# A change to a kernel

A Trainium2 kernel in raw Bass. Each change is traced through the code before it is run; then its result is given, and at the end why.

## The inputs

From the reference program:

~~~python
kernel_name = 'mk_xattn_seq_d4_seqx_r8_c7eb1f'
~~~

The reference program's inputs, by name, type and shape:

~~~text
x: float32 [4, 256, 256]
ctx_2048: float32 [4, 256, 256]
mask_BxS2_ik0: int32 [4, 256]
mask_1x1xSxS2_fc1: float32 [1, 1, 256, 256]
mask_Bx1xSxS2_ff1: float32 [4, 1, 256, 256]
mask_Bx1xSxS2_ff0: float32 [4, 1, 256, 256]
L0_xattn_q_w: float32 [256, 256]
L0_xattn_q_b: float32 [256]
L0_xattn_kv_w: float32 [256, 512]
L0_xattn_kv_b: float32 [512]
L0_xattn_out_w: float32 [256, 256]
L0_xattn_out_b: float32 [256]
L0_xattn_postnorm_w: float32 [256]
L0_xattn_mlp_w1: float32 [256, 1024]
L0_xattn_mlp_b1: float32 [1024]
L0_xattn_mlp_w2: float32 [1024, 256]
L0_xattn_mlp_b2: float32 [256]
L1_xattn_ln1_scale: float32 [256]
L1_xattn_ln1_offset: float32 [256]
L1_xattn_wq1: float32 [256, 2048]
L1_xattn_bq1: float32 [2048]
L1_xattn_wk1: float32 [256, 2048]
L1_xattn_bk1: float32 [2048]
L1_xattn_wv1: float32 [256, 2048]
L1_xattn_bv1: float32 [2048]
L1_xattn_wo1: float32 [2048, 256]
L1_xattn_bo1: float32 [256]
L1_xattn_bias_k1: float32 [1, 1, 16, 128]
L1_xattn_bias_v1: float32 [1, 1, 16, 128]
L1_xattn_ln2_scale: float32 [256]
L1_xattn_ln2_offset: float32 [256]
L1_xattn_wq2: float32 [256, 2048]
L1_xattn_bq2: float32 [2048]
L1_xattn_wk2: float32 [256, 2048]
L1_xattn_bk2: float32 [2048]
L1_xattn_wv2: float32 [256, 2048]
L1_xattn_bv2: float32 [2048]
L1_xattn_wo2: float32 [2048, 256]
L1_xattn_bo2: float32 [256]
L1_xattn_bias_k2: float32 [1, 1, 16, 128]
L1_xattn_bias_v2: float32 [1, 1, 16, 128]
L1_xattn_ln_mlp_scale: float32 [256]
L1_xattn_ln_mlp_offset: float32 [256]
L1_xattn_w_fc1: float32 [256, 1024]
L1_xattn_b_fc1: float32 [1024]
L1_xattn_w_fc2: float32 [1024, 256]
L1_xattn_b_fc2: float32 [256]
L2_xattn_ln1_s: float32 [256]
L2_xattn_ln1_b: float32 [256]
L2_xattn_w_qkv: float32 [256, 768]
L2_xattn_b_qkv: float32 [768]
L2_xattn_w_ao: float32 [256, 256]
L2_xattn_b_ao: float32 [256]
L2_xattn_ln2_s: float32 [256]
L2_xattn_ln2_b: float32 [256]
L2_xattn_w_q: float32 [256, 256]
L2_xattn_b_q: float32 [256]
L2_xattn_w_kv: float32 [256, 512]
L2_xattn_b_kv: float32 [512]
L2_xattn_w_co: float32 [256, 256]
L2_xattn_b_co: float32 [256]
L2_xattn_ln3_s: float32 [256]
L2_xattn_ln3_b: float32 [256]
L2_xattn_w1: float32 [256, 1024]
L2_xattn_b1: float32 [1024]
L2_xattn_w2: float32 [1024, 256]
L2_xattn_b2: float32 [256]
L3_xattn_Wq: float32 [256, 256]
L3_xattn_bq: float32 [256]
L3_xattn_Wk: float32 [256, 64]
L3_xattn_bk: float32 [64]
L3_xattn_Wv: float32 [256, 64]
L3_xattn_bv: float32 [64]
L3_xattn_Wo: float32 [256, 256]
L3_xattn_bo: float32 [256]
L3_xattn_gamma: float32 [256]
L3_xattn_beta: float32 [256]
~~~

## The kernel

This version passes the check below. Parts that the changes do not touch are left out, as marked.

~~~python
from contextlib import ExitStack
import concourse.bass as bass
from concourse import mybir
ALU = mybir.AluOpType
# ... lines 5 to 10 stand in the diff
T = 256
D = 256
KT = D // P
# ... lines 14 to 19 stand in the diff
PROBS = 4
BIG = -1.0e30
LOWEST = -3.0e38
KQ_BANK = [2, 2, 3, 2]
V_BANK = [3, 4]
G1, H1 = 4, 4
K1 = T + 1
# ... lines 27 to 33 stand in the diff
NCOL = sum(WIDTHS.values())
class Tally:
    def __init__(self, base, per):
        self.base, self.per = {n: base.get(n, 1) for n in per}, per
    def at(self, name, turn, k=0):
        return turn * self.per[name] + (self.base[name] + k)
    def since(self, name, turn, k):
# ... lines 41 to 47 stand in the diff
    small("2", scale=0.25, vrow="v2", orow="o2s", w=1, self_kv=True),
# ... lines 49 to 55 stand in the diff
    with ctx:
        def sb(name, shape, dt=F32):
            return ctx.enter_context(nc.sbuf_tensor(name, shape, dt))
        sems = {}
        def sem(name):
            if name not in sems:
                sems[name] = ctx.enter_context(nc.semaphore(name))
            return sems[name]
        bank = [ctx.enter_context(nc.psum_tensor(f"bank{i}", [P, 512], F32)) for i in range(8)]
        x_rows = sb("x_rows", [P, B * QT, D])
# ... lines 66 to 76 stand in the diff
        g_qkv = sb("g_qkv", [P, 3, KT, H1 * P])
        g_o = sb("g_o", [P, H1, D])
        g_bv = sb("g_bv", [P, H1 * P])
        g_key_v = sb("g_key_v", [P, H1, G1 * H1])
        kvT = sb("kvT", [P, KT, 2 * T])
# ... lines 82 to 90 stand in the diff
        oT = sb("oT", [P, 8, T])
        stats = sb("stats", [P, PROBS, 2, QT])
        sums = sb("sums", [P, 2, QT, QUAD])
        recips = sb("recips", [P, 2, QT * QUAD, SLOT])
# ... lines 95 to 108 stand in the diff
        bn = sb("bn", [P, QT, 6])
        mv_b = sb("mv_b", [P, QT, 2])
        mv = sb("mv", [P, B * QT, 2])
        ms = sb("ms", [P, B * QT])
        rstd = sb("rstd", [P, B * QT])
        def col(name, i):
            return cols[:, COL_AT[name] + i:COL_AT[name] + i + 1]
        def row(name):
            return rows[:, ROWS.index(name), :]
        def row2(name):
            return rows[:, ROWS.index(name):ROWS.index(name) + 1, :].to_broadcast([P, QT, D])
        base = {}
        def stage(turns, per):
            t = Tally(base, per)
# ... lines 123 to 134 stand in the diff
            n, turned, final = int(kind != "raw"), int(kind != "last"), int(kind == "last")
            st = stage(1, dict(l_bn=B * n, l_aggr=B * n, l_mv=B * n, l_ms=int(kind == "rms"), l_eps=n, l_rstd=n,
                               l_z=B * n, l_t=B * turned, l_h=B // 2 * turned, l_hv=B // 2 * turned,
                               l_out=B * final, l_store=16 * B * final))
            st.per |= dict(l_bn=n, l_aggr=n, l_mv=n)
            return st
        def mlp_stage():
            return stage(B, dict(m_h=FT, m_gelu=FT, m_y=1, m_resid=1, m_out=1))
        def wide_stage():
            return stage(G1 * B, dict(b_loaded=16, b_proj=6, b_kq=4, b_v=2, b_scores=2 * H1, b_rmax=2 * H1, b_negmax=H1,
                                      b_exp=2 * H1, b_recip=H1, b_probs=H1, b_t=H1, b_tout=H1, b_pv=H1,
                                      b_oout=H1, b_y=1, b_yout=1))
        def group_stage():
            return stage(G1, dict(c_qkv=16, c_bv=16, c_o=32, c_key=1, c_keyout=1))
        def key_stage():
            return stage(1, dict(d_t=2, d_tout=1, d_tvout=1, d_y=B, d_yout=B))
# ... lines 151 to 154 left out
        for j in (1, 2):
            S[f"l1{j}"] = norm_stage("ln")
            S[f"g1{j}"] = group_stage()
            S[f"b1{j}"] = wide_stage()
# ... lines 159 to 170 left out
        def end(st, name, turns=B):
            return S[st].base[name] + turns * S[st].per[name]
        block = ctx.enter_context(nc.Block())
        @block.sync
        def _(sp):
            def load(dst, src, name):
                sp.dma_start(dst, src).then_inc(sem(name), 16)
            load(ident[:, :], a["ident"], "s_const")
            load(marks["m16"][:, :], a["m16"], "s_const")
            load(marks["m8"][:, :], a["m8"], "s_const")
            load(cols[:, :], a["cols"], "s_const")
            load(hT[:, :, :, :], a["xT"].rearrange("b p k t -> p b k t"), "s_const")
            load(w_qkv[0][:, :, :, :], a["w_0"], "s_w0")
            load(w_o[0][:, :, :], a["wo_0"], "s_w0")
            load(rows[:, :, :].rearrange("p r d -> p (r d)"), a["rows"].to_broadcast([P, len(ROWS) * D]), "s_const")
            load(x_rows[:, :, :], a["x"], "s_const")
            for name in sorted(base):
                sp.sem_inc(sem(name), 1)
            def mlp_weights(n):
                load(w_m1[:, :, :], a[f"w1_{n}"], "s_wm")
                load(w_m2[:, :, :], a[f"w2_{n}"], "s_wm")
            def small_loads(c):
                st = S["a" + c["name"]]
                with sp.Fori(0, B) as b:
                    sp.wait_ge(sem("a_proj"), st.at("a_proj", b))
                    load(kvT[:, :, 0:T], hT[:, b, :, :] if "self_kv" in c else a["ctxT"][b], "a_loaded")
                    if c["name"] == "0":
                        load(kvT[:, :, T:2 * T], a["xT"][b], "a_loaded")
                        sp.wait_ge(sem("a_mask"), st.at("a_mask", b))
                        load(mask_i[:, :], a["mask"][b].to_broadcast([P, T]), "a_maskin")
                    elif c["name"] != "2":
                        sp.wait_ge(sem("a_max"), st.at("a_max", b))
# ... lines 203 to 205 left out
            sp.wait_ge(sem("a_proj"), end("a0", "a_proj"))
            for j in (1, 2):
                gs, bs = S[f"g1{j}"], S[f"b1{j}"]
                with sp.Fori(0, G1) as g:
                    sp.wait_ge(sem("b_proj"), bs.at("b_proj", g * B))
                    load(g_qkv[:, :, :, :], a[f"g{j}"][g], "c_qkv")
                    load(kvT[:, :, 0:T], a["ctxT"][0], "b_loaded")
                    sp.wait_ge(sem("b_v"), bs.at("b_v", g * B))
                    load(g_bv[:, :], a[f"gbv{j}"][g].to_broadcast([P, H1 * P]), "c_bv")
                    sp.wait_ge(sem("c_key"), gs.at("c_key", g))
                    load(g_o[:, :, :], a[f"go{j}"][g], "c_o")
                    load(g_key_v[:, :, :], a[f"gkey{j}"][g], "c_o")
                    with sp.Fori(1, B) as b:
                        sp.wait_ge(sem("b_proj"), bs.at("b_proj", g * B + b))
                        load(kvT[:, :, 0:T], a["ctxT"][b], "b_loaded")
                if j == 1:
                    sp.wait_ge(sem("m_y"), end("m0", "m_y"))
                    mlp_weights(1)
                    load(w_qkv[1][:, :, :, :], a["w_2"], "s_w1")
                    load(w_o[1][:, 0:4, :], a["wo_2"], "s_w1")
                    sp.wait_ge(sem("a_y"), end("a0", "a_y"))
                    load(w_qkv[0][:, :, :, :], a["w_2c"], "s_w0")
                    load(w_o[0][:, :, :], a["wo_2c"], "s_w0")
            sp.wait_ge(sem("a_max"), end("a0", "a_max"))
            load(mask_m[:, :], a["mask_2"], "s_m2")
            sp.wait_ge(sem("l_h"), end("l21", "l_h", 1))
            sp.wait_ge(sem("l_hv"), end("l21", "l_hv", 1))
            small_loads(SMALL[1])
            sp.wait_ge(sem("m_y"), end("m1", "m_y"))
            mlp_weights(2)
            sp.wait_ge(sem("a_y"), end("a2", "a_y"))
            load(w_qkv[1][:, :, :, :], a["w_3"], "s_w1")
# ... lines 238 to 240 left out
            for b in range(B):
                sp.wait_ge(sem("l_out"), S["l3"].at("l_out", 0, b + 1))
                sp.dma_start(a["out"][b], z[:, b * QT:(b + 1) * QT, :]).then_inc(sem("l_store"), 16)
            sp.wait_ge(sem("l_store"), end("l3", "l_store", 1))
        @block.tensor
        def _(pe):
            mm = nc.tensor.matmul
            def norm(name, src=z):
                st = S[name]
                for b in range(B):
                    if src is z:
                        pe.wait_ge(sem("l_z"), st.at("l_z", 0, b + 1))
                    for q in range(QT):
                        for k in range(KT):
                            last = nc.tensor.transpose(bank[b][:, k * T + q * P:k * T + (q + 1) * P],
                                                       src[:, b * QT + q, k * P:(k + 1) * P], ident[:, :])
# ... lines 257 to 259 left out
            def attention(c, wn):
                st = S["a" + c["name"]]
                w, wo = w_qkv[c["w"]], w_o[c["w"]]
                nh, nkv = c["heads"], c["kv"]
                vw = c["vheads"] * c["dh"]
# ... lines 265 to 290 stand in the diff
                    for t in range(nkv):
# ... lines 292 to 305 stand in the diff
                        if h >= lag:
                            free = "a_masked" if c["kinds"] == "mult" else "a_max"
# ... lines 308 to 320 stand in the diff
                                last = nc.tensor.transpose(tb[:, t % 2 * T + q * P:t % 2 * T + (q + 1) * P],
                                                           probs[:, h % PROBS, q, t * P:(t + 1) * P], ident[:, :])
                        last.then_inc(sem("a_t"), 1)
                    def outputs(g):
                        pe.wait_ge(sem("a_tout"), st.at("a_tout", b, QUAD * (g + 1)))
                        pe.wait_ge(sem("a_oout"), st.since("a_oout", b, g))
                        if g == 0:
                            pe.wait_ge(sem("a_vout"), st.at("a_vout", b, nkv))
                        for t in range(nkv):
                            for j in range(QUAD):
                                h = QUAD * g + j
                                last = mm(bank[6][SLOT * j:SLOT * (j + 1), 0:T],
                                          v_sb[:, t, c["head"](h)[3], :], pT[:, h % 6, t, :],
                                          start=(t == 0), stop=(t == nkv - 1), skip_group_check=True)
                        pe.wait_ge(sem("a_recip"), st.at("a_recip", b, g + 1))
                        for q in range(QT):
                            r = recips[:, g % 2, q * QUAD:(q + 1) * QUAD, :].rearrange("p j s -> p (j s)")
                            last = nc.tensor.transpose(bank[6][:, T + q * P:T + (q + 1) * P], r, ident[:, :])
                        last.then_inc(sem("a_pv"), 1)
                    ng = nh // QUAD
                    def project(g, q):
                        pe.wait_ge(sem("a_oout"), st.at("a_oout", b, g + 1))
                        if g == 0 and q == 1:
                            pe.wait_ge(sem("a_max"), st.at("a_max", b, nh))
                        return mm(bank[[7, 3][q]][:, 0:D], oT[:, g, q * P:(q + 1) * P], wo[:, g, :],
                                  start=(g == 0), stop=(g == ng - 1))
                    early = [(g, q) for q in range(QT) for g in range(ng - 2)]
                    for i in range(nh + QUAD + 1):
                        if i < nh:
                            scores(i)
                        if LAG <= i < nh + LAG:
                            transposes(i - LAG)
                        if i >= nh:
                            step, n = i - nh, QUAD
                            if i == nh:
# ... lines 356 to 358 left out
                            if i == nh + QUAD:
# ... lines 360 to 362 left out
                        elif i >= 2 * QUAD and i % QUAD == 0:
# ... lines 364 to 385 left out
            def wide(j):
                gs, st = S[f"g1{j}"], S[f"b1{j}"]
                with pe.Fori(0, G1) as g:
                    with pe.Fori(0, B) as b:
# ... lines 390 to 392 left out
                        def kq(h):
# ... lines 394 to 396 left out
                            elif h == 1:
                                pe.wait_ge(sem("b_kq"), st.at("b_kq", u, 1))
                            elif h == 2:
# ... lines 400 to 402 left out
                            for k in range(KT):
                                mm(out[:, 0:T], g_qkv[:, 1, k, h * P:(h + 1) * P], kvT[:, k, 0:T],
                                   start=(k == 0), stop=(k == KT - 1))
                            for k in range(KT):
                                last = mm(out[:, T:2 * T], g_qkv[:, 0, k, h * P:(h + 1) * P], hT[:, b, k, :],
                                          start=(k == 0), stop=(k == KT - 1))
                            last.then_inc(sem("b_proj"), 1)
                        def values(t):
                            if t == 1:
                                pe.wait_ge(sem("b_tout"), st.at("b_tout", u))
                            for k in range(KT):
                                last = mm(bank[V_BANK[t]][:, :], kvT[:, k, t * P:(t + 1) * P], g_qkv[:, 2, k, :],
                                          start=(k == 0), stop=(k == KT - 1))
                            last.then_inc(sem("b_proj"), 1)
                        def scores(h):
                            pe.wait_ge(sem("b_kq"), st.at("b_kq", u, h + 1))
                            for q in range(QT):
                                pe.wait_ge(sem("b_exp"), st.since("b_exp", u, 2 * (h - 1) + q + 1))
                                mm(bank[q][:, 0:K1], qT1[:, h % 2, q * P:(q + 1) * P], kT1[:, h % 2, :],
# ... lines 422 to 431 left out
                            last.then_inc(sem("b_t"), 1)
                        def outputs(h):
                            if h == 0:
                                pe.wait_ge(sem("b_v"), st.at("b_v", u, 2))
# ... lines 436 to 442 stand in the diff
                            pe.wait_ge(sem("b_oout"), st.at("b_oout", u, h + 1))
                            if h == 0:
                                pe.wait_ge(sem("b_yout"), st.at("b_yout", u))
                                pe.wait_ge(sem("c_keyout"), gs.at("c_keyout", g))
                                pe.wait_ge(sem("c_o"), gs.at("c_o", g, 32))
                            for q in range(QT):
                                last = mm(bank[[5, 7][q]][:, 0:D], oT1[:, h, q * P:(q + 1) * P], g_o[:, h, :],
                                          start=(h == 0), stop=(h == H1 - 1))
                            if h == H1 - 1:
# ... lines 452 to 475 left out
                    for h in range(H1):
                        last = mm(bank[7][0:G1 * H1, 0:D], g_key_v[:, h, :], g_o[:, h, :],
                                  start=(h == 0), stop=(h == H1 - 1))
                    last.then_inc(sem("c_key"), 1)
            def learned_key(j):
                st = S[f"d1{j}"]
                pe.wait_ge(sem("c_keyout"), end(f"g1{j}", "c_keyout", G1))
                pe.wait_ge(sem("b_yout"), end(f"b1{j}", "b_yout", G1 * B))
                for q in range(B * QT):
                    last = nc.tensor.transpose(bank[4 + q // B][0:G1 * H1, q % B * P:(q % B + 1) * P],
# ... lines 486 to 488 left out
                for b in range(B):
                    if b == 0:
                        pe.wait_ge(sem("d_tout"), st.at("d_tout", 0, 1))
                    elif b == 2:
                        pe.wait_ge(sem("d_tvout"), st.at("d_tvout", 0, 1))
                    for q in range(QT):
                        last = mm(bank[b][:, q * D:(q + 1) * D], p_keyT[:, (b * QT + q) * P:(b * QT + q + 1) * P],
                                  key_out[:, :], start=True, stop=True)
                    last.then_inc(sem("d_y"), 1)
            pe.wait_ge(sem("s_const"), 112)
            attention(SMALL[0], 32)
            norm("l0")
            mlp(0)
            for j in (1, 2):
                norm(f"l1{j}")
                wide(j)
# ... lines 505 to 517 left out
        def _(act):
            def norm(name, scale=None, offset=None):
                st = S[name]
                for b in range(0, B, 2):
                    act.wait_ge(sem("l_t"), st.at("l_t", 0, b + 1))
                    for k in range(KT):
                        last = nc.scalar.activation(hT[:, b, k, :], bank[b][:, k * T:(k + 1) * T], ACT.Identity,
                                                    bias=col(offset, k) if offset else 0.0,
                                                    scale=col(scale, k) if scale else 1.0)
                    last.then_inc(sem("l_h"), 1)
            def attention(c):
# ... lines 529 to 541 stand in the diff
                            act.wait_ge(sem("a_t"), st.at("a_t", b, h + 1))
                            act.wait_ge(sem("a_pv"), st.since("a_pv", b, (h - 6) // QUAD + 1))
                            for t in range(0, nkv, 2):
                                tb = bank[4 + t // 2] if nkv == 4 else bank[4 + h % 2]
# ... lines 546 to 548 left out
                        if i < nh:
                            act.wait_ge(sem("a_negmax"), st.at("a_negmax", b, i + 1))
                            if i % QUAD == 0:
                                act.wait_ge(sem("a_recip"), st.since("a_recip", b, i // QUAD - 1))
                            for q in range(QT):
                                s = probs[:, i % PROBS, q, 0:nkv * P]
                                last = nc.scalar.activation(s, s, ACT.Exp, bias=stats[:, i % PROBS, 1, q:q + 1],
                                                            scale=c["scale"], accum_out=sums[:, i // QUAD % 2, q, i % QUAD:i % QUAD + 1])
                            last.then_inc(sem("a_exp"), 1)
            def mlp(n, gelu):
                st = S[f"m{n}"]
                with act.Fori(0, B) as b:
                    act.wait_ge(sem("m_y"), st.at("m_y", b))
                    for f in range(FT):
                        act.wait_ge(sem("m_h"), st.at("m_h", b, f + 1))
                        nc.scalar.activation(h1T[:, f, :], bank[f % 4][:, 0:T], gelu,
                                             bias=col(f"b1{n}", f)).then_inc(sem("m_gelu"), 1)
            def wide(j):
                st = S[f"b1{j}"]
                scale = P ** -0.5
                with act.Fori(0, G1) as g:
                    with act.Fori(0, B) as b:
                        u = g * B + b
                        def kq(h):
                            act.wait_ge(sem("b_proj"), st.at("b_proj", u, [1, 4, 5, 6][h]))
                            act.wait_ge(sem("b_scores"), st.since("b_scores", u, 2 * (h - 1)))
                            src = bank[KQ_BANK[h]]
                            nc.scalar.activation(kT1[:, h % 2, 0:T], src[:, 0:T], ACT.Identity,
                                                 bias=cols[:, bass.ds(g * H1 + (COL_AT[f"bk{j}"] + h), 1)])
                            nc.scalar.activation(kT1[:, h % 2, T:K1], cols[:, bass.ds(g * H1 + (COL_AT[f"key{j}"] + h), 1)],
                                                 ACT.Copy)
                            nc.scalar.activation(qT1[:, h % 2, :], src[:, T:2 * T], ACT.Identity,
                                                 bias=cols[:, bass.ds(g * H1 + (COL_AT[f"bq{j}"] + h), 1)])\
                                .then_inc(sem("b_kq"), 1)
                        def exps(h):
                            act.wait_ge(sem("b_t"), st.since("b_t", u, h - 1))
                            act.wait_ge(sem("b_negmax"), st.at("b_negmax", u, h + 1))
                            for q in range(QT):
                                nc.scalar.activation(probs1[:, h % 2, q, :], bank[q][:, 0:K1], ACT.Exp,
                                                     bias=stats1[:, h % 2, 1, q:q + 1], scale=scale,
                                                     accum_out=stats1[:, h % 2, 2, q:q + 1]).then_inc(sem("b_exp"), 1)
# ... lines 590 to 596 stand in the diff
                        kq(1)
                        kq(2)
                        turned(0)
                        exps(1)
# ... lines 601 to 606 left out
            def learned_key(j):
                st = S[f"d1{j}"]
                act.wait_ge(sem("d_t"), st.at("d_t", 0, 1))
                nc.scalar.activation(p_keyT[:, 0:2 * T], bank[4][0:G1 * H1, :], ACT.Copy).then_inc(sem("d_tout"), 1)
# ... lines 611 to 628 left out
        def plain_wait(dve):
            dve.sem_inc(sem("e_step"), 1)
        @block.vector
        def _(dve):
            v = nc.vector
            def row_stats(name, b, src):
                st = S[name]
                plain_wait(dve)
                for q in range(QT):
                    last = v.bn_stats(bn[:, q, :], src[:, b * QT + q, :])
# ... lines 639 to 647 left out
            def rstd_of(name, kind, eps):
# ... lines 649 to 655 left out
                else:
                    v.tensor_scalar(ms[:, :], mv[:, :, 1], eps, None, ALU.add).then_inc(sem("l_eps"), 1)
                dve.wait_ge(sem("l_rstd"), st.at("l_rstd", 0, 1))
            def norm(name, kind, src, eps=0.0, scale=None, offset=None):
                st = S[name]
                if kind != "raw":
                    rstd_of(name, kind, eps)
                    for b in range(B):
                        for q in range(b * QT, (b + 1) * QT):
                            if kind == "rms":
                                last = v.tensor_scalar(z[:, q, :], src[:, q, :], rstd[:, q:q + 1], None, ALU.mult)
                            else:
                                last = v.tensor_scalar(z[:, q, :], src[:, q, :], mv[:, q, 0:1], rstd[:, q:q + 1],
                                                       ALU.subtract, ALU.mult)
                        last.then_inc(sem("l_z"), 1)
                for b in range(1, B, 2):
                    dve.wait_ge(sem("l_t"), st.at("l_t", 0, b + 1))
                    for k in range(KT):
                        turned = bank[b][:, k * T:(k + 1) * T]
                        if offset:
                            last = v.tensor_scalar(hT[:, b, k, :], turned, col(scale, k), col(offset, k),
                                                   ALU.mult, ALU.add)
                        elif scale:
                            last = v.tensor_scalar(hT[:, b, k, :], turned, col(scale, k), None, ALU.mult)
                        else:
                            last = v.tensor_copy(hT[:, b, k, :], turned)
                    last.then_inc(sem("l_hv"), 1)
            def last_norm(name, eps):
                st = S[name]
                rstd_of(name, "ln", eps)
                for b in range(B):
                    for q in range(b * QT, (b + 1) * QT):
                        last = v.scalar_tensor_tensor(z[:, q, :], x_rows[:, q, :], mv[:, q, 0:1], row("gamma"),
                                                      ALU.subtract, ALU.mult)
                    last.then_inc(sem("l_z"), 1)
                    dve.wait_ge(sem("l_z"), st.at("l_z", 0, b + 1))
                    for q in range(b * QT, (b + 1) * QT):
                        last = v.scalar_tensor_tensor(z[:, q, :], z[:, q, :], rstd[:, q:q + 1], row("beta"),
                                                      ALU.mult, ALU.add)
                    last.then_inc(sem("l_out"), 1)
            def attention(c, dst, norm_name):
                st = S["a" + c["name"]]
                nh, nkv, dh = c["heads"], c["kv"], c["dh"]
                v.memset(v_sb[:, :, :, dh:SLOT], 0.0)
                if c["name"] == "0":
                    v.memset(mask_a[:, T:2 * T], 0.0)
                if c["name"] == "2":
                    dve.wait_ge(sem("s_m2"), 16)
# ... lines 704 to 715 stand in the diff
                        ins = v.tensor_scalar(mask_a[:, 0:T], mask_i[:, :], 0.0, BIG, ALU.is_equal, ALU.mult)
                    elif c["kinds"] == "mult":
                        ins = v.tensor_scalar(mask_a[:, :], mask_m[:, :], -1.0, 10000.0 / c["scale"],
                                              ALU.add, ALU.mult)
                    else:
                        ins = v.tensor_scalar(mask_a[:, :], mask_m[:, :], 1.0 / c["scale"], None, ALU.mult)
                    ins.then_inc(sem("a_mask"), 1)
                    for t in range(nkv):
                        if t % 2 == 0:
                            dve.wait_ge(sem("a_proj"), st.at("a_proj", b, st.per["a_proj"] - nkv // 2 + t // 2 + 1))
                        vw = c["vheads"] * dh
                        v.tensor_tensor(
                            v_sb[:, t, 0:c["vheads"], 0:dh],
                            [bank[3], bank[7]][t // 2][:, t % 2 * T:t % 2 * T + vw].rearrange("p (h d) -> p h d", d=dh),
                            row(c["vrow"])[:, 0:vw].rearrange("p (h d) -> p h d", d=dh),
                            ALU.add).then_inc(sem("a_vout"), 1)
                    v.tensor_tensor(ys, xs, row2(c["orow"]), ALU.add).then_inc(sem("a_resid"), 1)
                    def times_mask(h):
                        dve.wait_ge(sem("a_scores"), st.at("a_scores", b, h + 1))
                        if h >= PROBS:
                            dve.wait_ge(sem("a_t"), st.at("a_t", b, h - PROBS + 1))
                        v.tensor_tensor(probs[:, h % PROBS, :, 0:T],
# ... lines 738 to 740 left out
                    def maxima(h):
                        if c["kinds"] == "mult":
                            dve.wait_ge(sem("a_masked"), st.at("a_masked", b, h + 1))
                        else:
                            dve.wait_ge(sem("a_scores"), st.at("a_scores", b, h + 1))
                            if h >= PROBS:
                                dve.wait_ge(sem("a_t"), st.at("a_t", b, h - PROBS + 1))
                        if h == 0:
                            dve.wait_ge(sem("a_mask"), st.at("a_mask", b, 1))
                        plain_wait(dve)
                        for q in range(QT):
                            if nkv == 4:
                                src, add = bank[h % 2 * 2 + q][:, :], mask_a[:, :]
                            else:
                                src, add = bank[h % 4][:, q * T:(q + 1) * T], mask_a[:, q * T:(q + 1) * T]
                            if c["kinds"] == "mult":
                                src = probs[:, h % PROBS, q, 0:T]
                            last = v.tensor_tensor_reduce(probs[:, h % PROBS, q, 0:nkv * P], src, add, 1.0, LOWEST,
# ... lines 759 to 763 left out
                    def invert(g):
                        dve.wait_ge(sem("a_exp"), st.at("a_exp", b, QUAD * (g + 1)))
# ... lines 766 to 768 left out
                        v.tensor_copy(recips[:, g % 2, :, :], recip[:, :, :].rearrange("p q (j o) -> p (q j) o", o=1)
                                      .to_broadcast([P, QT * QUAD, SLOT])).then_inc(sem("a_recip"), 1)
# ... lines 771 to 797 left out
            def mlp(n, norm_name=None):
                st = S[f"m{n}"]
                with dve.Fori(0, B) as b:
                    xs = x_rows[:, bass.ds(b * QT, QT), :]
                    v.tensor_tensor(xs, xs, row2(f"m{n}"), ALU.add).then_inc(sem("m_resid"), 1)
# ... lines 803 to 811 left out
            def wide(j):
# ... lines 813 to 819 left out
                with dve.Fori(0, G1) as g:
                    with dve.Fori(0, B) as b:
                        u = g * B + b
                        def values(t):
# ... lines 824 to 826 left out
                            v.tensor_tensor(v1[:, t, :], bank[V_BANK[t]][:, :], g_bv[:, :], ALU.add).then_inc(sem("b_v"), 1)
# ... lines 828 to 847 left out
                        def outputs(h):
# ... lines 849 to 851 left out
                            v.tensor_copy(oT1[:, h, :], bank[6][:, 0:T]).then_inc(sem("b_oout"), 1)
# ... lines 853 to 867 left out
                        for q in range(QT):
                            xq = x_rows[:, b * QT + q, :]
                            last = v.tensor_tensor(xq, bank[[5, 7][q]][:, 0:D], xq, ALU.add)
                        last.then_inc(sem("b_yout"), 1)
                    dve.wait_ge(sem("c_key"), gs.at("c_key", g, 1))
                    v.tensor_tensor(key_out[:, :], bank[7][0:G1 * H1, 0:D], key_out[:, :],
                                    ALU.add).then_inc(sem("c_keyout"), 1)
            def learned_key(j, norm_name):
                st = S[f"d1{j}"]
                dve.wait_ge(sem("d_t"), st.at("d_t", 0, 2))
                v.tensor_copy(p_keyT[:, 2 * T:4 * T], bank[5][0:G1 * H1, :]).then_inc(sem("d_tvout"), 1)
                for b in range(B):
                    dve.wait_ge(sem("d_y"), st.at("d_y", 0, b + 1))
                    xs = x_rows[:, b * QT:(b + 1) * QT, :]
                    v.tensor_tensor(xs, bank[b][:, :].rearrange("p (q d) -> p q d", q=QT), xs,
                                    ALU.add).then_inc(sem("d_yout"), 1)
# ... lines 884 to 905 left out
        def _(pool):
            nc.gpsimd.memset(half[:, :], -0.5).then_inc(sem("s_half"), 1)
            pool.wait_ge(sem("s_half"), 1)
            def one_head(c):
                st = S["a" + c["name"]]
# ... lines 911 to 921 stand in the diff
                pool.wait_ge(sem("l_eps"), st.at("l_eps", 0, 1))
                nc.gpsimd.tensor_tensor(rstd[:, :], ms[:, :], half[:, :], ALU.pow).then_inc(sem("l_rstd"), 1)
            pool.wait_ge(sem("s_const"), 112)
            one_head(SMALL[0])
# ... lines 926 to 933 left out
def _layouts(i):
    import numpy as np
    def tiles(w):
        return w.reshape(w.shape[0] // P, P, w.shape[1]).transpose(1, 0, 2)
    def turned(x):
# ... lines 939 to 959 stand in the diff
    o["mask_2"] = rows2(np.asarray(i["mask_1x1xSxS2_fc1"]))[0]
    o["mask_2c"] = rows2(np.asarray(i["mask_Bx1xSxS2_ff1"]))
    o["mask_3"] = rows2(np.asarray(i["mask_Bx1xSxS2_ff0"]))
    kv0, kvb0 = L0["kv_w"].reshape(D, D, 2), L0["kv_b"].reshape(D, 2)
    o["w_0"] = qkv(L0["q_w"], kv0[..., 0], kv0[..., 1])
    o["wo_0"] = slots(L0["out_w"], 16)
    wq2, wk2, wv2 = np.split(L2["w_qkv"], 3, 1)
    bq2, bk2, bv2 = np.split(L2["b_qkv"], 3)
    o["w_2"] = qkv(wq2, wk2, wv2)
    o["wo_2"] = slots(L2["w_ao"], 16)
    wkc, wvc = np.split(L2["w_kv"], 2, 1)
    bkc, bvc = np.split(L2["b_kv"], 2)
    o["w_2c"] = qkv(L2["w_q"], wkc, wvc)
# ... lines 973 to 979 stand in the diff
        o[f"w1_{n}"], o[f"w2_{n}"] = tiles(a), tiles(b)
    heads = G1 * H1
    for j in (1, 2):
        g = [tiles(L1[n + str(j)]).reshape(P, KT, G1, H1 * P).transpose(2, 0, 1, 3) for n in ("wq", "wk", "wv")]
        o[f"g{j}"] = np.stack(g, 2)
        o[f"go{j}"] = L1[f"wo{j}"].reshape(G1, H1, P, D).transpose(0, 2, 1, 3)
        o[f"gbv{j}"] = L1[f"bv{j}"].reshape(G1, 1, H1 * P)
        kv = np.zeros((G1, P, H1, heads), np.float32)
        bias_v = L1[f"bias_v{j}"].reshape(G1, H1, P)
        for a in range(G1):
# ... lines 990 to 1003 stand in the diff
                gamma=L3["gamma"], beta=L3["beta"])
    o["rows"] = np.concatenate([rows[n] for n in ROWS]).reshape(1, -1)
    return {n: np.ascontiguousarray(v) for n, v in o.items()}
def kernel(**inputs):
# ... lines 1008 to 1011 left out
    for name, v in _layouts(inputs).items():
        arrays[f"in_{name}"] = v
        a[name] = nc.dram_tensor(f"in_{name}", v.shape, mybir.dt.from_np(v.dtype), kind="ExternalInput").ap()
    a["out"] = nc.dram_tensor("out_dram", (B, P, QT, D), F32, kind="ExternalOutput").ap()
    build(nc, a)
    r = _run(nc, [arrays], core_ids=[0]).results[0]["out_dram"]
    return r.transpose(0, 2, 1, 3).reshape(B, T, D)
~~~

## The check

Each version is built for the chip and then run in the instruction-level simulator with its race detector on. The run must end, and the outputs must be finite and agree with the reference within bounds. A version can fail by a data race, a semaphore race, a deadlock, NaN or inf, wrong values, a read of memory that it has not written, or a refusal by the build. The simulator fills memory that was never written with NaN and refuses most reads of bytes that still belong to an earlier tile.

## Change 1, to the kernel above

~~~diff
--- before.py
+++ after.py
@@ -5,6 +5,7 @@
 ACT = mybir.ActivationFunctionType
 AX = mybir.AxisListType
 F32 = mybir.dt.float32
+F32R = mybir.dt.float32r
 I32 = mybir.dt.int32
 P = 128
 B = 4
@@ -14,6 +15,7 @@
 QT = T // P
 F = 4 * D
 FT = F // P
+HALF = P // 2
 SLOT = 32
 QUAD = P // SLOT
 LAG = 3
@@ -27,7 +29,8 @@
 COLS = ["q0", "k0", "b10", "post", "ln1s", "ln1o", "ln2s", "ln2o", "lnms", "lnmo", "b11",
         "l2s1", "l2b1", "q2", "k2", "l2s2", "l2b2", "q2c", "k2c", "l2s3", "l2b3", "b12", "q3", "k3",
         "bq1", "bk1", "key1", "bq2", "bk2", "key2"]
-WIDTHS = dict.fromkeys(COLS, KT) | dict.fromkeys(["b10", "b11", "b12"], FT) | {"k3": 1} | dict.fromkeys(
+TWICE = ["q0", "k0", "q2", "k2", "q2c", "k2c", "q3", "k3"]
+WIDTHS = dict.fromkeys(COLS, KT) | dict.fromkeys(TWICE, D // HALF) | dict.fromkeys(["b10", "b11", "b12"], FT) | {"k3": 1} | dict.fromkeys(
     ["bq1", "bk1", "key1", "bq2", "bk2", "key2"], G1 * H1)
 ROWS = ["v0", "o0", "m0", "o1", "o2", "m1", "v2", "o2s", "v2c", "o2c", "m2", "v3", "o3", "gamma", "beta"]
 COL_AT = {n: sum(WIDTHS[m] for m in COLS[:i]) for i, n in enumerate(COLS)}
@@ -41,7 +44,7 @@
         return self.at(name, turn, max(k, 0))
 def small(name, **k):
     wide = dict(name=name, heads=16, dh=16, kv=KT, kinds="mult", qcol="q" + name, kcol="k" + name,
-                head=lambda h: (h // 8, h % 8, h // 8, h), ktiles=2, marks="m16", vheads=16)
+                head=lambda h: (h // 4, h % 4, h // 4, h), ktiles=4, marks="m16", vheads=16)
     return wide | k
 SMALL = [
     small("0", kv=4, kinds="add", scale=1.0 / 16, vrow="v0", orow="o0", w=0, first="x"),
@@ -49,7 +52,7 @@
     small("2c", scale=0.25, vrow="v2c", orow="o2c", w=0),
     small("3", heads=32, dh=8, kinds="add", scale=8.0 ** -0.5, vrow="v3", orow="o3", w=1, marks="m8",
           vheads=8, ktiles=1,
-          head=lambda h: (h % 4 // 2, h % 2 * 8 + h // 4, 0, h // 4)),
+          head=lambda h: (h % 4, h // 4, 0, h // 4)),
 ]
 def build(nc, a):
     ctx = ExitStack()
@@ -66,11 +69,11 @@
         y_rows = sb("y_rows", [P, B * QT, D])
         hT = sb("hT", [P, B, KT, T])
         ident = sb("ident", [P, P])
-        marks = {"m16": sb("m16", [P, 8]), "m8": sb("m8", [P, 16])}
+        marks = {"m16": sb("m16", [P, 4]), "m8": sb("m8", [P, 8])}
         cols = sb("cols", [P, NCOL])
         rows = sb("rows", [P, len(ROWS), D])
         half = sb("half", [P, B * QT])
-        w_qkv = [sb(f"w_qkv{i}", [P, 3, KT, D]) for i in range(2)]
+        w_qkv = [sb(f"w_qkv{i}", [P, 5, KT, D]) for i in range(2)]
         w_o = [sb("w_o0", [P, 4, D]), sb("w_o1", [P, 8, D])]
         w_m1 = sb("w_m1", [P, KT, F])
         w_m2 = sb("w_m2", [P, FT, D])
@@ -82,9 +85,9 @@
         mask_i = sb("mask_i", [P, T], I32)
         mask_m = sb("mask_m", [P, QT * T])
         mask_a = sb("mask_a", [P, QT * T])
-        qT = sb("qT", [P, KT, T])
-        q_one = sb("q_one", [P, 4, T])
-        kT = sb("kT", [P, 2, 2 * T])
+        qT = sb("qT", [P, 4, 2, T], F32R)
+        q_one = sb("q_one", [P, 4, 2, T], F32R)
+        kT = sb("kT", [P, 4, 2 * T], F32R)
         v_sb = sb("v_sb", [P, 4, 16, SLOT])
         probs = sb("probs", [P, PROBS, QT, 2 * T])
         pT = sb("pT", [P, 6, 4, T])
@@ -95,14 +98,14 @@
         recip = sb("recip", [P, QT, QUAD])
         recipT = sb("recipT", [P, T])
         kT1 = sb("kT1", [P, 2, K1])
-        qT1 = sb("qT1", [P, 2, T])
-        v1 = sb("v1", [P, QT, H1 * P])
+        qT1 = mask_a[:, :].rearrange("p (a t) -> p a t", a=2)
+        v1 = probs[:, 0, :, :]
         probs1 = sb("probs1", [P, 2, QT, K1])
-        pT1 = sb("pT1", [P, 2, QT, T])
-        oT1 = sb("oT1", [P, H1, T])
+        pT1 = probs[:, 1, :, :]
+        oT1 = probs[:, 2, :, :].rearrange("p a (b t) -> p (a b) t", b=2)
         stats1 = sb("stats1", [P, 2, 4, QT])
         p_key = sb("p_key", [P, B * QT, G1 * H1])
-        p_keyT = sb("p_keyT", [G1 * H1, B * T])
+        p_keyT = probs[0:G1 * H1, 3, :, :].rearrange("p a t -> p (a t)")
         key_out = sb("key_out", [G1 * H1, D])
         h1T = pT[:, 0:2, :, :].rearrange("p a t q -> p (a t) q")
         z = pT[:, 2:4, :, :].rearrange("p a t q -> p (a t) q")
@@ -123,12 +126,18 @@
             for n, v in per.items():
                 base[n] = base.get(n, 1) + turns * v
             return t
+        def k_bank(c, i):
+            if c["kv"] == 4:
+                return bank[[2, 4, 5, 6][i]][:, :]
+            return bank[[2, 4][i // 2]][:, i % 2 * T:(i % 2 + 1) * T]
+        def k_banks(c):
+            return c["ktiles"] * c["kv"] // 4 if c["ktiles"] > 1 else 1
         def small_stage(c):
             nq, nh = c["heads"] // QUAD, c["heads"]
             return stage(B, dict(
                 a_loaded=32 if c["name"] == "0" else 16, a_maskin=0 if c["name"] == "2" else 16,
-                a_mask=1, a_proj=5 if c["kv"] == 4 else 3, a_qout=KT,
-                a_kout=c["ktiles"], a_vout=c["kv"], a_qone=nh, a_scores=nh,
+                a_mask=1, a_proj=2 + k_banks(c) + c["kv"] // 2, a_qhigh=4, a_qlow=4,
+                a_khigh=c["ktiles"], a_klow=c["ktiles"], a_vout=c["kv"], a_qone=nh, a_scores=nh,
                 a_masked=nh if c["kinds"] == "mult" else 0, a_max=nh, a_negmax=nh, a_exp=nh, a_inv=nq, a_recip=nq,
                 a_t=nh, a_tout=nh, a_pv=nq, a_rout=nq, a_oout=nq, a_y=1, a_resid=1, a_yout=1))
         def norm_stage(kind):
@@ -265,26 +274,22 @@
                 pe.wait_ge(sem(f"s_w{c['w']}"), wn)
                 with pe.Fori(0, B) as b:
                     pe.wait_ge(sem("a_max"), st.at("a_max", b))
-                    for i in range(KT):
+                    def twice(out, part, i, x):
                         for k in range(KT):
-                            last = mm(bank[0][:, i * T:(i + 1) * T], w[:, 0, k, i * P:(i + 1) * P],
-                                      hT[:, b, k, :], start=(k == 0), stop=(k == KT - 1))
-                    last.then_inc(sem("a_proj"), 1)
+                            last = mm(out, w[:, 2 * part + i // 2, k, i % 2 * P:(i % 2 + 1) * P], x(k),
+                                      start=(k == 0), stop=(k == KT - 1))
+                        return last
+                    for i in range(4):
+                        last = twice(bank[i // 2][:, i % 2 * T:(i % 2 + 1) * T], 0, i, lambda k: hT[:, b, k, :])
+                        if i % 2:
+                            last.then_inc(sem("a_proj"), 1)
                     if "self_kv" not in c:
                         pe.wait_ge(sem("a_loaded"), st.at("a_loaded", b, st.per["a_loaded"]))
-                    n = 1
                     for i in range(c["ktiles"]):
-                        if nkv == 4:
-                            out = bank[n][:, :]
-                        else:
-                            out = bank[n][:, i * T:(i + 1) * T]
-                        for k in range(KT):
-                            last = mm(out, w[:, 1, k, i * P:(i + 1) * P],
-                                      hT[:, b, k, :] if "self_kv" in c else kvT[:, k, 0:nkv * P],
-                                      start=(k == 0), stop=(k == KT - 1))
-                        if nkv == 4 or i == c["ktiles"] - 1:
+                        last = twice(k_bank(c, i), 1, i,
+                                     lambda k: hT[:, b, k, :] if "self_kv" in c else kvT[:, k, 0:nkv * P])
+                        if nkv == 4 or i % 2 or c["ktiles"] == 1:
                             last.then_inc(sem("a_proj"), 1)
-                            n += 1
                     if "self_kv" in c:
                         pe.wait_ge(sem("a_loaded"), st.at("a_loaded", b, 16))
                     pe.wait_ge(sem("a_yout"), st.at("a_yout", b))
@@ -292,14 +297,16 @@
                         vb = [bank[3], bank[7]][t // 2]
                         for k in range(KT):
                             last = mm(vb[:, t % 2 * T:t % 2 * T + vw], kvT[:, k, t * P:(t + 1) * P],
-                                      w[:, 2, k, 0:vw], start=(k == 0), stop=(k == KT - 1))
+                                      w[:, 4, k, 0:vw], start=(k == 0), stop=(k == KT - 1))
                         if t % 2:
                             last.then_inc(sem("a_proj"), 1)
                     def scores(h):
                         pe.wait_ge(sem("a_qone"), st.at("a_qone", b, h + 1))
                         kt_ = c["head"](h)[2]
                         if h == 0:
-                            pe.wait_ge(sem("a_kout"), st.at("a_kout", b, st.per["a_kout"]))
+                            pe.wait_ge(sem("a_klow"), st.at("a_klow", b, min(2, c["ktiles"])))
+                        elif c["ktiles"] > 1 and h % QUAD == 0:
+                            pe.wait_ge(sem("a_klow"), st.at("a_klow", b, kt_ + 1))
                         if h == (1 if nkv == 4 else 3):
                             pe.wait_ge(sem("a_vout"), st.at("a_vout", b, 2))
                         lag = 2 if nkv == 4 else 4
@@ -308,13 +315,16 @@
                             pe.wait_ge(sem(free), st.at(free, b, h - lag + 1))
                         for q in range(QT):
                             out = bank[h % 2 * 2 + q][:, :] if nkv == 4 else bank[h % 4][:, q * T:(q + 1) * T]
-                            last = mm(out, q_one[:, h % 4, q * P:(q + 1) * P], kT[:, kt_, 0:nkv * P],
-                                      start=True, stop=True)
+                            for part in range(2):
+                                last = mm(out, q_one[:, h % 4, part, q * P:(q + 1) * P], kT[:, kt_, 0:nkv * P],
+                                          start=(part == 0), stop=(part == 1))
                         last.then_inc(sem("a_scores"), 1)
                     def transposes(h):
                         pe.wait_ge(sem("a_exp"), st.at("a_exp", b, h + 1))
                         lag = 1 if nkv == 4 else 2
                         pe.wait_ge(sem("a_tout"), st.since("a_tout", b, h - lag + 1))
+                        if h == 0:
+                            pe.wait_ge(sem("a_klow"), st.at("a_klow", b, c["ktiles"]))
                         for t in range(nkv):
                             tb = bank[4 + t // 2] if nkv == 4 else bank[4 + h % 2]
                             for q in range(QT):
@@ -436,7 +446,7 @@
                             pe.wait_ge(sem("b_tout"), st.at("b_tout", u, h + 1))
                             pe.wait_ge(sem("b_oout"), st.at("b_oout", u, h))
                             for t in range(QT):
-                                last = mm(bank[6][:, 0:T], v1[:, t, h * P:(h + 1) * P], pT1[:, h % 2, t, :],
+                                last = mm(bank[6][:, 0:T], v1[:, t, h * P:(h + 1) * P], pT1[:, h % 2, t * T:(t + 1) * T],
                                           start=(t == 0), stop=(t == QT - 1))
                             last.then_inc(sem("b_pv"), 1)
                         def project(h):
@@ -529,13 +539,19 @@
                 st = S["a" + c["name"]]
                 nh, nkv = c["heads"], c["kv"]
                 with act.Fori(0, B) as b:
+                    for i in range(4):
+                        if i % 2 == 0:
+                            act.wait_ge(sem("a_proj"), st.at("a_proj", b, i // 2 + 1))
+                        if i == 0:
+                            act.wait_ge(sem("a_qone"), st.at("a_qone", b))
+                        nc.scalar.activation(qT[:, i, 0, :], bank[i // 2][:, i % 2 * T:(i % 2 + 1) * T], ACT.Identity,
+                                             bias=col(c["qcol"], i)).then_inc(sem("a_qhigh"), 1)
                     for i in range(c["ktiles"]):
-                        act.wait_ge(sem("a_proj"), st.at("a_proj", b, 2 + i if nkv == 4 else 2))
+                        act.wait_ge(sem("a_proj"), st.at("a_proj", b, 3 + (i if nkv == 4 else i // 2)))
                         if i == 0:
                             act.wait_ge(sem("a_scores"), st.at("a_scores", b))
-                        src = bank[1 + i][:, :] if nkv == 4 else bank[1][:, i * T:(i + 1) * T]
-                        nc.scalar.activation(kT[:, i, 0:nkv * P], src, ACT.Identity,
-                                             bias=col(c["kcol"], i)).then_inc(sem("a_kout"), 1)
+                        nc.scalar.activation(kT[:, i, 0:nkv * P], k_bank(c, i), ACT.Identity,
+                                             bias=col(c["kcol"], i)).then_inc(sem("a_khigh"), 1)
                     for i in range(nh + LAG):
                         if i >= LAG:
                             h = i - LAG
@@ -590,7 +606,7 @@
                         def turned(h):
                             act.wait_ge(sem("b_t"), st.at("b_t", u, h + 1))
                             act.wait_ge(sem("b_pv"), st.since("b_pv", u, h - 1))
-                            nc.scalar.activation(pT1[:, h % 2, :, :].rearrange("p t q -> p (t q)"), bank[4][:, :],
+                            nc.scalar.activation(pT1[:, h % 2, :], bank[4][:, :],
                                                  ACT.Copy).then_inc(sem("b_tout"), 1)
                         kq(0)
                         exps(0)
@@ -704,12 +720,20 @@
                 with dve.Fori(0, B) as b:
                     xs = x_rows[:, bass.ds(b * QT, QT), :]
                     ys = dst[:, bass.ds(b * QT, QT), :]
-                    dve.wait_ge(sem("a_proj"), st.at("a_proj", b, 1))
-                    for i in range(KT):
-                        if i == 0:
-                            dve.wait_ge(sem("a_qone"), st.at("a_qone", b))
-                        v.tensor_scalar(qT[:, i, :], bank[0][:, i * T:(i + 1) * T], col(c["qcol"], i), None,
-                                        ALU.add).then_inc(sem("a_qout"), 1)
+                    for i in range(4):
+                        if i % 2 == 0:
+                            dve.wait_ge(sem("a_qhigh"), st.at("a_qhigh", b, i + 2))
+                        v.scalar_tensor_tensor(qT[:, i, 1, :], bank[i // 2][:, i % 2 * T:(i % 2 + 1) * T],
+                                               col(c["qcol"], i), qT[:, i, 0, :],
+                                               ALU.add, ALU.subtract).then_inc(sem("a_qlow"), 1)
+                    for i in range(c["ktiles"]):
+                        if nkv == 4 or c["ktiles"] == 1:
+                            dve.wait_ge(sem("a_khigh"), st.at("a_khigh", b, i + 1))
+                        elif i % 2 == 0:
+                            dve.wait_ge(sem("a_khigh"), st.at("a_khigh", b, i + 2))
+                        low = kT[HALF:P, i, 0:nkv * P]
+                        v.scalar_tensor_tensor(low, k_bank(c, i)[HALF:P, :], col(c["kcol"], i)[HALF:P, :], low,
+                                               ALU.add, ALU.subtract).then_inc(sem("a_klow"), 1)
                     if st.per["a_maskin"]:
                         dve.wait_ge(sem("a_maskin"), st.at("a_maskin", b, 16))
                     if c["name"] == "0":
@@ -911,11 +935,12 @@
                 with pool.Fori(0, B) as b:
                     for h in range(c["heads"]):
                         if h == 0:
-                            pool.wait_ge(sem("a_qout"), st.at("a_qout", b, KT))
+                            pool.wait_ge(sem("a_qlow"), st.at("a_qlow", b, 4))
                         pool.wait_ge(sem("a_scores"), st.since("a_scores", b, h - 3))
                         tile, mark, _, _ = c["head"](h)
-                        nc.gpsimd.tensor_tensor(q_one[:, h % 4, :], qT[:, tile, :],
-                                                marks[c["marks"]][:, mark:mark + 1].to_broadcast([P, T]),
+                        nc.gpsimd.tensor_tensor(q_one[:, h % 4, :, :].rearrange("p a t -> p (a t)"),
+                                                qT[:, tile, :, :].rearrange("p a t -> p (a t)"),
+                                                marks[c["marks"]][:, mark:mark + 1].to_broadcast([P, 2 * T]),
                                                 ALU.mult).then_inc(sem("a_qone"), 1)
             def power(name):
                 st = S[name]
@@ -939,21 +964,25 @@
         return x.reshape(B, T, KT, P).transpose(0, 3, 2, 1)
     def vec(v):
         return v.reshape(-1, P).T
+    def vec2(v):
+        return np.tile(v.reshape(-1, HALF).T, (2, 1))
     def slots(wo, dh):
         n = wo.shape[0] // dh
         out = np.zeros((n, SLOT, D), wo.dtype)
         out[:, :dh] = wo.reshape(n, dh, D)
         return tiles(out.reshape(n * SLOT, D))
     def qkv(q, k, v):
-        return np.stack([tiles(q), tiles(k), tiles(v)], 1)
+        doubled = [np.repeat(w.reshape(D, D // HALF, 1, HALF), 2, 2).reshape(D, 2 * D) for w in (q, k)]
+        parts = [w[:, n * D:(n + 1) * D] for w in doubled for n in range(2)] + [v]
+        return np.stack([tiles(w) for w in parts], 1)
     L0, L1, L2, L3 = ({n[9:]: np.asarray(w) for n, w in i.items() if n.startswith(f"L{b}_xattn_")} for b in range(4))
     o = {}
     x, c = np.asarray(i["x"]), np.asarray(i["ctx_2048"])
     o["x"] = x.reshape(B * QT, P, D).transpose(1, 0, 2)
     o["xT"], o["ctxT"] = turned(x), turned(c)
     o["ident"] = np.eye(P, dtype=np.float32)
-    o["m16"] = np.repeat(np.eye(8, dtype=np.float32), 16, 0)
-    o["m8"] = np.repeat(np.eye(16, dtype=np.float32), 8, 0)
+    o["m16"] = np.tile(np.repeat(np.eye(4, dtype=np.float32), 16, 0), (2, 1))
+    o["m8"] = np.tile(np.repeat(np.eye(8, dtype=np.float32), 8, 0), (2, 1))
     o["mask"] = np.asarray(i["mask_BxS2_ik0"]).reshape(B, 1, T)
     def rows2(m):
         return m.reshape(-1, QT, P, T).transpose(0, 2, 1, 3).reshape(-1, P, QT * T)
@@ -973,7 +1002,7 @@
     o["wo_2c"] = slots(L2["w_co"], 16)
     wq3 = L3["Wq"].reshape(D, 8, 4, 8).transpose(0, 2, 1, 3).reshape(D, D)
     bq3 = L3["bq"].reshape(8, 4, 8).transpose(1, 0, 2).reshape(D)
-    wide3 = [np.concatenate([w, w] + [np.zeros_like(w)] * 2, 1) for w in (L3["Wk"], L3["Wv"])]
+    wide3 = [np.concatenate([w] + [np.zeros_like(w)] * 3, 1) for w in (L3["Wk"], L3["Wv"])]
     o["w_3"] = qkv(wq3, *wide3)
     o["wo_3"] = slots(L3["Wo"], 8)
     for n, (a, b) in enumerate(((L0["mlp_w1"], L0["mlp_w2"]), (L1["w_fc1"], L1["w_fc2"]), (L2["w1"], L2["w2"]))):
@@ -990,14 +1019,13 @@
             for b in range(H1):
                 kv[a, :, b, a * H1 + b] = bias_v[a, b]
         o[f"gkey{j}"] = kv
-    bk3 = L3["bk"]
     cols = dict(q0=L0["q_b"], k0=kvb0[:, 0], b10=L0["mlp_b1"], post=L0["postnorm_w"], ln1s=L1["ln1_scale"],
                 ln1o=L1["ln1_offset"], ln2s=L1["ln2_scale"], ln2o=L1["ln2_offset"], lnms=L1["ln_mlp_scale"],
                 lnmo=L1["ln_mlp_offset"], b11=L1["b_fc1"], l2s1=L2["ln1_s"], l2b1=L2["ln1_b"], q2=bq2, k2=bk2,
                 l2s2=L2["ln2_s"], l2b2=L2["ln2_b"], q2c=L2["b_q"], k2c=bkc, l2s3=L2["ln3_s"], l2b3=L2["ln3_b"],
-                b12=L2["b1"], q3=bq3, k3=np.concatenate([bk3, bk3]), bq1=L1["bq1"], bk1=L1["bk1"],
+                b12=L2["b1"], q3=bq3, k3=L3["bk"], bq1=L1["bq1"], bk1=L1["bk1"],
                 key1=L1["bias_k1"], bq2=L1["bq2"], bk2=L1["bk2"], key2=L1["bias_k2"])
-    o["cols"] = np.concatenate([vec(cols[n].reshape(-1)) for n in COLS], 1)
+    o["cols"] = np.concatenate([(vec2 if n in TWICE else vec)(cols[n].reshape(-1)) for n in COLS], 1)
     rows = dict(v0=kvb0[:, 1], o0=L0["out_b"], m0=L0["mlp_b2"], o1=L1["bo1"], o2=L1["bo2"], m1=L1["b_fc2"],
                 v2=bv2, o2s=L2["b_ao"], v2c=bvc, o2c=L2["b_co"], m2=L2["b2"],
                 v3=np.concatenate([L3["bv"], np.zeros(D - 64, np.float32)]), o3=L3["bo"],
~~~

### Trace

1. The hunks in order.
 - Constants: F32R, HALF=64, TWICE widths; `small` gets ktiles=4 and heads `(h // 4, h % 4, h // 4, h)`; layer 3 gets `(h % 4, h // 4, 0, h // 4)`.
 - SBUF: marks shrink; w_qkv has 5 parts; qT, q_one and kT grow and become F32R; qT1 becomes a view of mask_a; v1, pT1, oT1 and p_keyT become views of probs slots 0, 1, 2 and 3.
 - Stage counts: k_bank, k_banks, a_proj, and a_qhigh/a_qlow/a_khigh/a_klow in place of a_qout/a_kout.
 - PE: doubled projections, two score matmuls per q, new a_klow waits, pT1 indexing in wide.
 - ACT: Q and K high parts. DVE: low parts. Pool: 2T-wide marking.
 - Host layouts: doubled weights, vec2, marks, wide3, bk3.

2. Does SBUF still hold it? Every `sb` line is visible. In bytes per partition:
 - x_rows, y_rows, hT 24576; ident 512; marks 48; cols 175·4=700; rows 15360; half 32: 41228.
 - w_qkv 2·10240, w_o 12288, w_m1 and w_m2 16384: 90380.
 - g_qkv 12288, g_o 4096, g_bv 2048, g_key_v 256, kvT 4096: 113164.
 - masks 1024+2048+2048; qT, q_one, kT 3·8192: 142860.
 - v_sb 8192, probs 16384, pT 24576, oT 8192: 200204.
 - stats and sums 128, recips 2048, recip 32, recipT 1024, kT1 2056, probs1 4112, stats1 64, p_key 512, key_out 1024: 211204.
 - bn 48, mv_b 16, mv 64, ms 32, rstd 32: 211396.
 The Trainium skill's SBUF page gives 224 KiB less 16 KiB of descriptor scratch, about 208 KiB. Over 1 KB remains, tight but inside even with small rounding of the odd sizes.

3. Do the a_proj counts agree? `a_proj=2 + k_banks(c) + c["kv"] // 2`. Layer 0: 2+4+2=8. PE increments at Q i=1 and 3, at each of four K tiles, and at V t=1 and 3: 8. Layers 2 and 2c: 2+2+1=5, with K increments at i=1 and 3. Layer 3: 2+1+1=4, through `c["ktiles"] == 1`. ACT's K wait `3 + (i if nkv == 4 else i // 2)` gives 3..6, or 3,3,4,4, or 3. DVE's V wait is 8-2+1=7 and 8 for layer 0, 5-1+1=5 for layer 2. The counts match. Each of the four new semaphores has a single incrementing engine, and its increments match `per`: 4, 4, ktiles, ktiles.

4. PSUM collisions between ACT and DVE. ACT reads bank 0 for Q i=0,1 and bank 1 for i=2,3. DVE waits `a_qhigh` i+2: 2 before bank 0, 4 before bank 1. K in layer 0 has one tile per bank, and DVE waits khigh i+1. With kv=2 two tiles share bank 2 or 4, and DVE waits i+2 at each even i. Layer 3 waits 1. PE increments a shared bank only after its second half. No same-bank overlap is left.

5. Can scores or transposes overwrite a bank whose low part is still being read? Layer 0: score 0 writes banks 0 and 1 after a_qone 1, which follows Pool's `a_qlow` 4. Score 1 writes banks 2 and 3: `min(2, c["ktiles"])` klow covers bank 2, a_vout 2 covers bank 3. Transposes write banks 4 and 5, and bank 6 follows later; `if h == 0` waits klow 4. With kv=2, score 2 takes bank 2 after klow 2, and transposes take bank 4 after klow 4. Layer 3 holds only tile 0, and klow 1 covers it. Ordered.

6. Next turn: may Q and K projections land on banks still in use? PE waits a_max of the full previous turn for score banks 0..3. For banks 4 and 5, `outputs` of the last group has waited a_tout for all heads; for bank 6, `project` has waited a_oout ng. Bank 3 and 7 reuse waits a_yout. Across stages PE reaches attention through `norm`, whose l_z wait, or before layer 3 PE's `m_out` wait, follows evacuation of the earlier results. Closed by those waits, with `norm`'s closing `l_h` and `l_hv` waits for its own transposes in banks 0..3.

7. SBUF hazards on qT and kT. ACT waits `st.at("a_qone", b)` before rewriting qT; DVE's part follows qhigh. Pool reads both parts after qlow 4. ACT rewrites kT after all previous a_scores; DVE's in-place low half follows khigh. PE's wait at heads 4, 8 and 12 is klow kt_+1 = 2, 3, 4, so each tile is complete before use. Within q_one, `a_scores` since h-3 covers slot h-4.

8. Operands. `low` is SBUF at partition 64, its PSUM input is `[HALF:P, :]` and its scalar is `[HALF:P, :]`: one start quadrant, and only one PSUM tensor, as the skill's PSUM page requires. Pool touches only SBUF. Both score operands are F32R, and all writers of q_one and kT write F32R: ACT, DVE, Pool. PSUM outputs stay fp32, 512 or 256 columns. The Trainium skill does not say more on float32r inputs to elementwise instructions, so some risk stays there.

9. Is the arithmetic right? The doubling repeats every 64 columns, so partitions 0..63 and 64..127 hold equal values. kT holds the high part below and the low part above. Part 0 supplies q-high times both, part 1 q-low times both; the sum is the full product. `start=(part == 0)` begins each group, and the groups in a bank follow one another, so clearing the bits of a finished half harms nothing.

10. Head mapping. Layer 0, h=5: tile 1, mark 1, rows 16..31 of a 64-row tile, column 80 = 5·16. Layer 3, h=31: tile 3, mark 7; wq3 order (4, 8, 8) gives tile s=h%4, group h//4. k3 has 64 entries, one vec2 column, width 1. The Wk padding reaches 256 columns and only tile 0 is used. w index `2 * part + i // 2` gives 0,1 for Q and 2,3 for K; V is 4. Consistent.

11. Aliased views. v1 is [P,2,512], pT1 [P,2,512] with `t * T` slices, oT1 [P,4,256], p_keyT [16,1024]: the sizes equal the old ones. Could attention still hold probs or mask_a when wide starts? mlp, norm and b_proj lie between, after a_y and a_yout consumed every probability. After wide, attention 2 writes probs and mask_a only behind its norm, which follows d_yout, which follows PE's last p_keyT read. Slots 0..3 are disjoint inside wide, and mask_a has no writer there among the printed lines but ACT, through its view qT1. The left-out lines of DVE `wide` (813 to 819) cannot be checked.

12. Deadlock? SP's kvT load waits only on earlier turns; PE's Q feeds ACT, then DVE, then Pool, then score 0; DVE's klow needs ACT's khigh, which needs K from PE, issued before V and scores. V waits only a_yout of earlier turns. No cycle.

13. The forecast is a pass. The riskiest new access is PE's transpose into bank 4 while DVE may still read K there; the wait on `a_klow` for `c["ktiles"]` closes it. The remaining doubts are the tight SBUF total and builder rules on float32r.

Verdict before the run: it passes the check (chance of passing: 80 in 100).

### Result

The version failed with a semaphore race.

~~~text
SemaphoreRace: Activation (I-7221) waits for semaphore $113 a_proj >= 2, which can be met by SP (I-72) (incremented it to 1), PE (I-403) (incremented it to 2) and also by PE (I-403) (incremented it to 2), PE (I-407) (incremented it to 3): on hardware the wait may pass after either.
~~~

## Trying a fix

The message lists two sets that bring a_proj to 2: SP's initial increment plus PE I-403, or PE I-403 plus I-407 with SP's increment still missing. ACT's `st.at("a_proj", b, 1)` asks for base 1 plus one. The change put the increment under `if i % 2`, so Q now gives two before `a_loaded` is awaited. Before it, Q gave one, and K's increments followed `a_loaded`, whose DMA SP issues after its whole `sem_inc` loop. PE's opening `a_max` wait is too early a proof: in `sorted(base)`, `a_max` comes before `a_proj`. ACT could then pass its `a_proj` wait with SP's increment late. A repair can order SP's `a_proj` increment before I-407. Waiting for the base count in PE, ahead of the loop, does so for every later increment. ACT's opening `a_qone` wait already orders SP's increments of `a_khigh`, `a_klow`, `a_qhigh` and `a_qlow`.

~~~diff
--- before.py
+++ after.py
@@ -273,4 +273,5 @@
                 vw = c["vheads"] * c["dh"]
                 pe.wait_ge(sem(f"s_w{c['w']}"), wn)
+                pe.wait_ge(sem("a_proj"), st.at("a_proj", 0))
                 with pe.Fori(0, B) as b:
                     pe.wait_ge(sem("a_max"), st.at("a_max", b))
~~~

In layer 0 the new wait asks for 1, which only SP can supply, so both Q increments follow it and ACT's count of 2 has one meaning. Later stages wait for a total that PE has already produced, so no deadlock arises and no count or space total changes. The risk is a second fault hidden by this early one: a data race in the aliased views, or values rounded by float32r. That keeps the chance below certainty. Chance of passing: 82 in 100.

The patched version passed the check.

The run confirms that PE's wait for base 1 of `a_proj`, ahead of the loop, removes the race; the patched version was not run on a chip. It cures the fault by real order: both Q increments now follow SP's. It gives up only PE's freedom to start layer 0's Q before that increment, and keeps the whole change. In later stages the count is already reached. That `a_qone` orders the four new counts is read from the code, and the run shows no race there.

## Why change 1 failed

The rule that decides: an increment that a wait does not count, but that could help to meet it in place of one that it counted, is safe only when ordered after the wait, or after the increments that it counted. SP's starting increment and PE's second one stood in neither order. `s_const` 112 and `s_w0` 32 gave no help, because they count loads issued before the loop over `sorted(base)`. What protected these lines before the change was PE's wait for the full `a_loaded` count between its first and second increment.

On a chip, by the code's arithmetic, this pair does no harm: either way I-403 has completed and bank 0 is ready, and a late SP increment only delays a wait. Only the checker objects; no chip run is shown.

The trace in hindsight. Step 3 went wrong. It matched totals (8, 5, 4) and wrote that "Each of the four new semaphores has a single incrementing engine". That is false: `for name in sorted(base): sp.sem_inc(sem(name), 1)` makes SP an incrementer of every one of them, and of `a_proj`. The step took the base of 1 as present when PE began counting, and asked only how many increments arrive, not which ones can make up a value.

Running the first turn by hand, with the place of each SP increment in sorted order beside PE's waits, shows it. The removed lines had one `last.then_inc(sem("a_proj"), 1)` after the whole Q loop, so the move to two was in the diff to be seen.

Step 12 examined waiting cycles only, and step 13 left semaphore races out of its doubts. Step 12's line that V waits only `a_yout` also misses layer 2, where `if "self_kv" in c:` makes PE wait for this turn's `a_loaded` before V; that load waits only on earlier work, so its finding of no cycle stands. The space sum in step 2 recounts correctly, and the patched version leaves it as it was.

To carry over. Where one engine sets a semaphore's starting value and another counts on it, a change that adds an early increment calls for a check that the starting increment is ordered before enough of the others that no wait value can be met without it.
